# A change to a kernel

A Trainium2 kernel in raw Bass. Each change is traced through the code before it is run; then its result is given, and at the end why.

## The inputs

From the reference program:

~~~python
kernel_name = 'mk_audio_tower_d1_tok_aud1d512_r4_cd9c0c'
~~~

The reference program's inputs, by name, type and shape:

~~~text
x: float32 [4, 20000]
L0_tok_W: float32 [48, 128]
L0_tok_b: float32 [128]
L0_tok_effective_scale: float32 [1]
L0_attn_q_real: float32 [128]
L0_attn_q_imag: float32 [128]
L0_attn_k_real: float32 [128]
L0_attn_k_imag: float32 [128]
L0_attn_v_real: float32 [128]
L0_attn_v_imag: float32 [128]
L0_ffn_W_router: float32 [128, 8]
L0_ffn_W1: float32 [8, 128, 512]
L0_ffn_b1: float32 [8, 512]
L0_ffn_W2: float32 [8, 512, 128]
L0_ffn_b2: float32 [8, 128]
~~~

## The kernel

This version passes the check below. Parts that the changes do not touch are left out, as marked.

~~~python
from contextlib import ExitStack
import numpy as np
import concourse.bass as bass
from concourse import mybir
F32 = mybir.dt.float32
F16 = mybir.dt.float16
BF16 = mybir.dt.bfloat16
I32 = mybir.dt.int32
U32 = mybir.dt.uint32
ALU = mybir.AluOpType
ACT = mybir.ActivationFunctionType
AX = mybir.AxisListType.X
P = 128
B, L = 4, 20000
SEG, STRIDE = 48, 24
N = (L - SEG) // STRIDE + 1
T = -(-N // P)
LAST = N - (T - 1) * P
NP = T * P
KH = N // 2
NT = B * T
E, H = 8, 512
HC = H // P
K = SEG + 1
EPS_LN = 1e-5
MIN_NORM = 1e-15
MAX_NORM = 1.0 - 0.004
S = 2 * P
R = B * N + S
DUMMY = E * R
ROW = P + 2
NS = (2 * B * N + E * (S - 1)) // S
RING = 4
NOWHERE = 16384.0
WC = 512
NCH = 2 * E
GROUPS = [(c * T + a, c * T + z) for c in range(B) for a, z in ((0, 4), (4, T))]
NGR = len(GROUPS)
W_MAX0, W_SCALE, W_SPLIT0 = 0, 11, 12
def build(nc, x, wb, scale1, tables, filters, wr, w1, b1t, w2, b2, out):
    ctx = ExitStack()
    with ctx:
        def sb(name, shape, dt=F32):
            return ctx.enter_context(nc.sbuf_tensor(name, shape, dt))
        def sem(name):
            return ctx.enter_context(nc.semaphore(name))
        ps = ctx.enter_context(nc.psum_tensor("ps", [P, 8, 512], F32))
        def banks(b, cols):
            return ps[:, b:b + -(-cols // 512), :].rearrange("p b c -> p (b c)")[:, 0:cols]
        tab = sb("tab", [P, 4 * P])
        cos_t, sin_t, ident = tab[:, 0:P], tab[:, P:2 * P], tab[:, 2 * P:3 * P]
# ... lines 52 to 55 left out
        wr_sb = sb("wr_sb", [P, E])
        b1_sb = sb("b1_sb", [P, E * HC])
        b2_sb = sb("b2_sb", [P, E])
        wall = sb("wall", [P, NCH + 2, WC])
        raw = [wall[:, k + 2, :] for k in range(NCH)]
# ... lines 61 to 67 left out
        g32 = sb("g32", [P, P])
        cv32 = sb("cv32", [P, P])
# ... lines 70 to 74 left out
        mx_part, mx_all = sb("mx_part", [P, 6]), sb("mx_all", [P, 6])
# ... lines 76 to 80 left out
        own_rows = sb("own_rows", [P, E])
        pick = sb("pick", [P, E, P], BF16)
# ... lines 83 to 86 left out
        bst = sb("bst", [P, T, 6])
        f, frs = sb("f", [P, NT]), sb("frs", [P, NT])
        tmp = sb("tmp", [P, 5, NT])
        half_c, mhalf_c = sb("half_c", [P, T]), sb("mhalf_c", [P, T])
        th = sb("th", [P, 2])
        xn = sb("xn", [P, T, P])
        xTh, xTl = sb("xTh", [P, B * NP], F16), sb("xTl", [P, B * NP], F16)
        yTh, yTl = sb("yTh", [P, B * NP], F16), sb("yTl", [P, B * NP], F16)
# ... lines 95 to 104 left out
        def halves(row):
            return row[:, :, 0:P].bitcast(F16)
# ... lines 107 to 111 left out
        GN = max(z - a for a, z in GROUPS)
# ... lines 113 to 144 left out
        xbuf = nc.dram_tensor("xbuf", [DUMMY + S, ROW], F32, kind="Internal").ap()
        ybuf = nc.dram_tensor("ybuf", [2 * B * N, P], F32, kind="Internal").ap()
        (ld_tab, ld_wb, ld_filt, ld_small, ld_w1, ld_w2, st_out) = map(sem, (
            "ld_tab", "ld_wb", "ld_filt", "ld_small", "ld_w1", "ld_w2", "st_out"))
        ld_seg = [sem(f"ld_seg{b}") for b in range(B)]
        (filt_ready, filt_mm, filt_cp, mx_ready, mx_red, splits_ready, ident_ready, c_mm, cc_ready, c24_ready, c3_mm, pool_c,
         ones_seg, pad_const, w_scaled, wh_ready, wl_ready) = map(sem, (
             "filt_ready", "filt_mm", "filt_cp", "mx_ready", "mx_red", "splits_ready", "ident_ready",
             "c_mm", "cc_ready", "c24_ready", "c3_mm", "pool_c", "ones_seg", "pad_const", "w_scaled", "wh_ready", "wl_ready"))
        (segT_mm, segT_ready, z_mm, z_ready, scale_ready, sq_in, sq_ready, clamp_ready, tanh_ready, var1_ready,
         inv1_ready, f_ready, xn_ready, h_ready, xT_mm, xTh_ready, xTl_ready, y_mm, yh_ready, yl_ready, v_mm,
         v_ready) = map(sem, (
# ... lines 157 to 175 left out
        C_G, C_V, C_R, C_1, C_2, C_B = range(6)
        TAIL = 6
        def route_steps(t):
            first = [g for g, (_, z) in enumerate(GROUPS) if z + TAIL == t]
            second = [g for g, (_, z) in enumerate(GROUPS) if z + TAIL + 1 == t]
            return first, second
        NSTEP = NT + TAIL + 2
        block = ctx.enter_context(nc.Block())
        @block.sync
        def _(sp):
            sp.dma_start(tab[:], tables).then_inc(ld_tab, 16)
            sp.dma_start(filt[:], filters).then_inc(ld_filt, 16)
            for b in range(B):
# ... lines 189 to 191 left out
                if b == 0:
                    sp.wait_ge(ones_seg, 1)
                sp.dma_start(seg[0:LAST, b, T - 1, 0:SEG],
                             bass.AP(tensor=x.tensor, offset=b * L + STRIDE * P * (T - 1),
                                     ap=[[STRIDE, LAST], [1, SEG]])).then_inc(ld_seg[b], 16)
                if b == 0:
                    sp.dma_start(wb_sb[:], wb).then_inc(ld_wb, 16)
                    sp.dma_start(sc_in[:], scale1).then_inc(ld_wb, 16)
                    for dst, src in ((wr_sb, wr), (b1_sb, b1t), (b2_sb, b2)):
                        sp.dma_start(dst[:], src).then_inc(ld_small, 16)
            sp.dma_start(wall[:, 2 + E:2 + 2 * E, :], w2.rearrange("p (k c) -> p k c", c=WC)).then_inc(ld_w2, 16)
            sp.dma_start(wall[:, 2:2 + E, :], w1.rearrange("p (k c) -> p k c", c=WC)).then_inc(ld_w1, 16)
            def store_pad(row0):
                sp.dma_start(xbuf[row0, :].rearrange("(p j) d -> p j d", j=2), pad_row[:])\
                    .then_inc(pads_stored, 16)
            sp.wait_ge(pad_const, 1)
            store_pad(slice(DUMMY, DUMMY + S))
            for g, (a, z) in enumerate(GROUPS):
# ... lines 210 to 215 left out
            def load_rows(i, u, row0):
                n = RING * i + u
                sp.wait_ge(xe_mm, n + 1)
                sp.wait_ge(ix_ready, n + 1)
                sp.wait_ge(wy_ready, n + 1)
                sp.dma_start(xin[:, u % RING, :, :],
                             xbuf[row0, :].rearrange("(p j) d -> p j d", j=2)).then_inc(xin_ready[u % RING], 16)
            def row_of(n):
                return bass.ds(sp.value_load(tab_row[0:1, n], min_val=0, max_val=DUMMY), S)
# ... lines 225 to 232 left out
            def load_results(b):
                src = ybuf[2 * N * b:2 * N * (b + 1), :].rearrange("(n k) d -> n (k d)", k=2)
                dst = yin[b].rearrange("p i k d -> p i (k d)")
                sp.dma_start(dst[:, 0:T - 1, :], src[0:N - LAST, :].rearrange("(i p) d -> p i d", p=P))\
                    .then_inc(yin_ready[b], 16)
                sp.dma_start(dst[0:LAST, T - 1, :], src[N - LAST:N, :]).then_inc(yin_ready[b], 16)
# ... lines 239 to 249 left out
        def _(pool):
            pool.memset(seg[:, :, T - 1, :], 0.0)
            pool.memset(mx_part[:], 0.0)
            pool.drain()
            pool.memset(seg[:, :, :, SEG:K], 1.0).then_inc(ones_seg, 1)
            pool.memset(half_c[:], 0.5)
            pool.memset(mhalf_c[:], -0.5).then_inc(pool_c, 1)
            pool.wait_ge(mx_ready, 1)
            pool.partition_all_reduce(mx_all[:, C_G:C_1], mx_part[:, C_G:C_1], P,
                                      bass.bass_isa.ReduceOp.max).then_inc(mx_red, 1)
            def norm(b):
                c = slice(b * T, (b + 1) * T)
                pool.wait_ge(sq_in, b + 1)
                pool.tensor_tensor(tmp[:, 1, c], tmp[:, 0, c], half_c[:], ALU.pow).then_inc(sq_ready, 1)
            def inverse(b):
                c = slice(b * T, (b + 1) * T)
                pool.wait_ge(var1_ready, b + 1)
                pool.tensor_tensor(tmp[:, 4, c], tmp[:, 3, c], mhalf_c[:], ALU.pow).then_inc(inv1_ready, 1)
            def embed(b):
                c = slice(b * T, (b + 1) * T)
                pool.wait_ge(xn_ready, b + 1)
                pool.tensor_tensor(h[:, c, :], h[:, c, :], f[:, c].unsqueeze(2).broadcast_to([P, T, P]),
                                   ALU.mult).then_inc(h_ready, 1)
            norm(0)
            norm(1)
            inverse(0)
            norm(2)
            inverse(1)
            norm(3)
            inverse(2)
            inverse(3)
            for b in range(B):
                embed(b)
            pool.memset(prob[:, :, N:NP], 0.0)
# ... lines 284 to 298 left out
                for k in range(2):
                    pool.iota(rows[k][:, b * T:b * T + T, ROW - 1], pattern=[[2 * P, T]], base=2 * N * b + k,
                              channel_multiplier=2, **exact)
            pool.tensor_tensor(own_rows[:], ident[:, 0:E], ident[:, E:2 * E], ALU.add)
            pool.drain()
            pool.tensor_tensor(own_rows[:], own_rows[:], ident[:, 2 * E:3 * E], ALU.add)
            pool.drain()
            pool.tensor_copy(pick[:], own_rows[:].unsqueeze(2).broadcast_to([P, E, P]))
            pool.drain().then_inc(pool_c, 1)
            pool.memset(pad_row[:, :, ROW - 1], NOWHERE)
            pool.drain().then_inc(pad_const, 1)
            for free in (xe_mm, ix_ready, wy_ready):
                pool.sem_inc(free, RING)
            for r in range(RING):
                pool.indirect_dma_start(
                    ybuf, bass.IndirectOffsetOnAxis(ap=nowhere[:], axis=0), pad_row[:, 0, 0:P], None,
                    bounds_check=2 * B * N - 1, oob_is_err=False).then_inc(yb_free[r], 16)
            todo = [(g, t, k) for g, (a, z) in enumerate(GROUPS) for t in range(a, z) for k in range(2)]
            def dispatch():
                g, t, k = todo.pop(0)
                if (t, k) == (GROUPS[g][0], 0):
                    pool.wait_ge(slot_ready, g + 1)
                    pool.wait_ge(dup_ready[g], 16)
                pool.indirect_dma_start(
                    xbuf, bass.IndirectOffsetOnAxis(ap=slot[:, k, t:t + 1], axis=0), rows[k][:, t, :], None,
                    bounds_check=DUMMY - 1, oob_is_err=False).then_inc(dispatched, 16)
            for t in range(NT):
# ... lines 326 to 330 left out
                if t == W_MAX0 + 8:
                    pool.wait_ge(mx_ready, 2)
                    pool.partition_all_reduce(mx_all[:, C_1:], mx_part[:, C_1:], P,
                                              bass.bass_isa.ReduceOp.max).then_inc(mx_red, 1)
                for _ in range(2 + t % 2):
                    if GROUPS[todo[0][0]][1] + TAIL + 1 <= t + 1:
# ... lines 337 to 339 left out
            def give_back(i, u):
                n = RING * i + u
                for j in range(2):
                    pool.wait_ge(y_ready, 2 * n + j + 1)
                    pool.sem_inc(y_seen, 1)
                    pool.indirect_dma_start(
                        ybuf, bass.IndirectOffsetOnAxis(ap=ixy[:, u % RING, j:j + 1], axis=0),
                        yb[:, u % RING, j, :], None,
                        bounds_check=2 * B * N - 1, oob_is_err=False).then_inc(yb_free[u % RING], 16)
# ... lines 349 to 353 left out
        def _(act):
            def seg_copy(b):
                act.wait_ge(segT_mm, b + 1)
                if b >= 2:
                    act.wait_ge(z_mm, b - 1)
                nc.scalar.copy(segT[:, b % 2, :], banks(4 * (b % 2), NP)[0:K, :]).then_inc(segT_ready, 1)
            def z_copy(b):
                act.wait_ge(z_mm, b + 1)
                nc.scalar.copy(h[:, b * T:b * T + T, :].rearrange("p t d -> p (t d)"),
                               banks(2, NP)).then_inc(z_ready, 1)
            def tanh_norm(b):
                act.wait_ge(clamp_ready, b + 1)
                nc.scalar.activation(tmp[:, 2, b * T:b * T + T], tmp[:, 1, b * T:b * T + T], ACT.Tanh)\
                    .then_inc(tanh_ready, 1)
            def project(b):
                cols = slice(b * NP, (b + 1) * NP)
                act.wait_ge(xT_mm, b + 1)
                nc.scalar.copy(xTh[:, cols], banks(4, NP)).then_inc(xTh_ready, 1)
                if b + 1 < B:
                    tanh_norm(b + 1)
                act.wait_ge(y_mm, b + 1)
                nc.scalar.copy(yTh[:, cols].rearrange("p (k c) -> p k c", k=2),
                               ps[:, 6:8, 0:NP // 2]).then_inc(yh_ready, 1)
                act.wait_ge(v_mm, b + 1)
                nc.scalar.activation(v32[:, b * T:b * T + T, :].rearrange("p t d -> p (t d)"), banks(0, NP),
                                     ACT.Copy, scale=inv2[:, C_V:C_V + 1]).then_inc(v_ready, 1)
            act.wait_ge(ld_wb, 32)
            nc.scalar.activation(th[:, 0:1], sc_in[:], ACT.Tanh).then_inc(scale_ready, 1)
            seg_copy(0)
            seg_copy(1)
# ... lines 384 to 387 left out
            z_copy(2)
            tanh_norm(0)
            z_copy(3)
            act.wait_ge(splits_ready, 1)
            for b in range(B):
                project(b)
            def softmax_exp(t):
                u = t % 2
                act.wait_ge(nb_ready, t + 1)
                if t >= 2:
                    act.wait_ge(pT_mm, t - 1)
                    act.wait_ge(o_used, t - 1)
                nc.scalar.activation(prob[:, u, 0:N].rearrange("p (k c) -> p k c", k=2),
                                     ps[:, 2 * u:2 * u + 2, 0:KH], ACT.Exp, bias=nbias[:, u:u + 1],
                                     scale=inv_s[:], accum_out=rsum[:, u:u + 1]).then_inc(p_ready, 1)
            softmax_exp(0)
            for t in range(NSTEP):
                m = t - 4
                if 0 <= m < NT:
                    act.wait_ge(x2_ready, m + 1)
                    nc.scalar.copy(halves(rowA)[:, m, 0:P], x2f[:, m % 2, :]).then_inc(x2h_ready, 1)
                m = t - 5
                if 0 <= m < NT:
                    act.wait_ge(x2T_mm, m + 1)
                    nc.scalar.copy(x2T[:, m % 2, :], ps[:, 7, 0:P].bitcast(F16)).then_inc(x2T_ready, 1)
                if t < NT:
                    act.wait_ge(pT_mm, t + 1)
                    if t >= 2:
                        act.wait_ge(o_mm, t - 1)
                    nc.scalar.copy(probT[:, t % 2, :], banks(4, NP)).then_inc(pT_ready, 1)
                if t + 1 < NT:
                    softmax_exp(t + 1)
                if 0 <= m < NT:
                    act.wait_ge(lg_mm, m + 1)
                    nc.scalar.copy(lg[:, m, :], ps[:, 5, NP - 512:NP - 512 + E]).then_inc(lg_ready, 1)
                for g in route_steps(t)[0]:
                    a, z = GROUPS[g]
                    act.wait_ge(d_ready, g + 1)
                    nc.scalar.activation(gate[:, 1, a:z], gate[:, 0, a:z], ACT.Exp,
                                         scale=inv2[:, C_R:C_R + 1]).then_inc(e_ready, 1)
                k = t - W_SPLIT0
                if 0 <= k < NCH:
                    if k == 0:
                        act.wait_ge(w_scaled, 1)
                        act.wait_ge(c_mm, 1)
                    if k >= 2:
                        act.wait_ge(wl_ready, k - 1)
                    c = C_1 if k < E else C_2
                    nc.scalar.activation(w_hi[k], raw[k], ACT.Copy, scale=sc2[:, c:c + 1]).then_inc(wh_ready, 1)
            def take_rows(i, u):
                n = RING * i + u
                act.wait_ge(xe_mm, n + 1 + RING)
                nc.scalar.copy(xeT[:, u % 2, :], ps[:, 4 + u % 2, 0:S].bitcast(F16)).then_inc(xe_ready, 1)
            def high(i, u):
                n = RING * i + u
                for q in range(2):
                    act.wait_ge(hu_ready, 2 * n + q + 1)
                    nc.scalar.copy(huh[:, u % 2, q * 2 * S:(q + 1) * 2 * S],
                                   hu[:, u % 2, q * 2 * S:(q + 1) * 2 * S]).then_inc(huh_ready, 1)
            def weigh(i, u):
                n = RING * i + u
                act.wait_ge(e_mm, n + 1)
                act.wait_ge(wy_ready, n + 1 + RING)
                act.wait_ge(yb_free[u % RING], 32 * (i + u // RING) + 16)
                for j in range(2):
                    nc.scalar.activation(yb[:, u % RING, j, :], ps[:, 6 + u % 2, j * P:(j + 1) * P], ACT.Copy,
                                         scale=wy[:, u % RING, j:j + 1]).then_inc(y_ready, 1)
            take_rows(0, 0)
            take_rows(0, 1)
            high(0, 0)
            act.wait_ge(h_mm, 2)
            take_rows(0, 2)
            high(0, 1)
# ... lines 461 to 467 left out
        def _(dve):
            own = nc.vector
            dve.wait_ge(ld_tab, 16)
            dve.wait_ge(ld_filt, 16)
            own.tensor_scalar(filt[:], filt[:], 1.0 / P, None, ALU.mult)
# ... lines 473 to 478 left out
            for q in range(3):
                own.scalar_tensor_tensor(fa[:, q, :], sin_t, fneg[:, q:q + 1], fa[:, q, :], ALU.mult, ALU.add)
                own.scalar_tensor_tensor(fb[:, q, :], cos_t, filt[:, 2 * q + 1:2 * q + 2], fb[:, q, :],
                                         ALU.mult, ALU.add)
            dve.drain().then_inc(filt_ready, 1)
            own.tensor_copy(identh[:], ident)
            own.tensor_copy(trib[:], tab[:, 3 * P:4 * P]).then_inc(ident_ready, 1)
            dve.wait_ge(filt_mm, 1)
            own.tensor_copy(cqk[:].rearrange("p a c -> p (a c)"), ps[:, 6, 0:2 * P]).then_inc(filt_cp, 1)
            own.tensor_copy(cv32[:], ps[:, 6, 2 * P:3 * P])
            dve.wait_ge(filt_mm, 2)
            own.tensor_copy(g32[:], ps[:, 7, 0:P])
            dve.drain()
            dve.wait_ge(pool_c, 1)
            own.reduce_max(mx_part[:, C_G:C_G + 1], g32[:], AX, apply_absolute_value=True)
            own.reduce_max(mx_part[:, C_V:C_V + 1], cv32[:], AX, apply_absolute_value=True)
            dve.wait_ge(ld_small, 3 * 16)
            own.reduce_max(mx_part[:, C_R:C_R + 1], wr_sb[:], AX, apply_absolute_value=True)
            dve.drain().then_inc(mx_ready, 1)
            def make_scales(c):
                own.tensor_scalar(mx_all[:, c], mx_all[:, c], 2.0 ** -40, None, ALU.max)
                dve.drain()
                bits = mx_all[:, c].bitcast(I32)
                own.tensor_scalar(bits, bits, 0x7F800000, None, ALU.bitwise_and)
                dve.drain()
                own.tensor_scalar(sc2[:, c].bitcast(I32), bits, -1.0, float((254 + 14) << 23), ALU.mult, ALU.add)
                dve.drain()
                own.reciprocal(inv2[:, c], sc2[:, c])
                dve.drain()
            def split(hi, lo, full, c):
                own.tensor_scalar(hi[:], full[:], sc2[:, c:c + 1], None, ALU.mult)
                dve.drain()
                own.scalar_tensor_tensor(lo[:], full[:], sc2[:, c:c + 1], hi[:], ALU.mult, ALU.subtract)
            def stats(b):
                c = slice(b * T, (b + 1) * T)
                dve.wait_ge(z_ready, b + 1)
                for i in range(T):
                    own.bn_stats(bst[:, i, :], h[:, b * T + i, :])
                dve.drain()
                for i in range(T):
                    own.bn_aggr(zmv[:, b * T + i, :], bst[:, i, :])
                dve.drain()
                own.tensor_tensor(tmp[:, 0, c], zmv[:, c, 0], zmv[:, c, 0], ALU.mult)
                dve.drain()
                own.tensor_tensor(tmp[:, 0, c], tmp[:, 0, c], zmv[:, c, 1], ALU.add)
                if b == 0:
                    dve.wait_ge(scale_ready, 1)
                    own.tensor_tensor(th[:, 1:2], th[:, 0:1], th[:, 0:1], ALU.mult)
                dve.drain()
                own.tensor_scalar(tmp[:, 0, c], tmp[:, 0, c], th[:, 1:2], float(P), ALU.mult, ALU.mult)
                dve.drain().then_inc(sq_in, 1)
            def ball(b):
                c = slice(b * T, (b + 1) * T)
                fb_, t1, t2, t3 = f[:, c], tmp[:, 1, c], tmp[:, 2, c], tmp[:, 3, c]
                dve.wait_ge(sq_ready, b + 1)
                own.tensor_copy(fb_, t1)
                dve.drain()
                own.tensor_scalar(t1, t1, MIN_NORM, None, ALU.max)
                dve.drain().then_inc(clamp_ready, 1)
                own.reciprocal(t3, t1)
                dve.wait_ge(tanh_ready, b + 1)
                dve.drain()
                own.tensor_tensor(t2, t2, t3, ALU.mult)
                dve.drain()
                own.tensor_tensor(fb_, fb_, t2, ALU.mult)
                dve.drain()
                own.tensor_scalar(fb_, fb_, MIN_NORM, None, ALU.max)
                dve.drain()
                own.reciprocal(fb_, fb_)
                dve.drain()
                own.tensor_scalar(fb_, fb_, MAX_NORM, 1.0, ALU.mult, ALU.min)
                dve.drain()
                own.scalar_tensor_tensor(fb_, fb_, th[:, 0:1], t2, ALU.mult, ALU.mult)
                dve.drain()
                own.tensor_tensor(t3, fb_, fb_, ALU.mult)
                dve.drain()
                own.tensor_tensor(t3, t3, zmv[:, c, 1], ALU.mult)
                dve.drain()
                own.tensor_scalar(t3, t3, EPS_LN, None, ALU.add)
                dve.drain().then_inc(var1_ready, 1)
            def first_norm(b):
                c = slice(b * T, (b + 1) * T)
                dve.wait_ge(inv1_ready, b + 1)
                own.tensor_tensor(frs[:, c], f[:, c], tmp[:, 4, c], ALU.mult)
                dve.drain()
                if b:
                    dve.wait_ge(xT_mm, b)
                for i in range(T):
                    t = b * T + i
                    own.tensor_scalar(xn[:, i, :], h[:, t, :], zmv[:, t, 0:1], frs[:, t:t + 1],
                                      ALU.subtract, ALU.mult)
                dve.drain().then_inc(xn_ready, 1)
            def low_halves(b):
                cols = slice(b * NP, (b + 1) * NP)
                dve.wait_ge(xTh_ready, b + 1)
                own.tensor_tensor(xTl[:, cols], banks(4, NP), xTh[:, cols], ALU.subtract).then_inc(xTl_ready, 1)
                dve.wait_ge(yh_ready, b + 1)
                own.tensor_tensor(yTl[:, cols].rearrange("p (k c) -> p k c", k=2), ps[:, 6:8, 0:NP // 2],
                                  yTh[:, cols].rearrange("p (k c) -> p k c", k=2), ALU.subtract)\
                   .then_inc(yl_ready, 1)
            stats(0)
            dve.wait_ge(mx_red, 1)
            own.tensor_scalar(mx_all[:, 0:C_1], mx_all[:, 0:C_1], float(P), None, ALU.mult)
            dve.drain()
            make_scales(slice(C_G, C_1))
# ... lines 584 to 586 left out
            split(cvh, cvl, cv32, C_V)
            split(wrh, wrl, wr_sb, C_R)
            dve.drain().then_inc(splits_ready, 1)
            stats(1)
            ball(0)
            stats(2)
            first_norm(0)
            ball(1)
            low_halves(0)
            stats(3)
            first_norm(1)
            ball(2)
            low_halves(1)
            first_norm(2)
            ball(3)
            low_halves(2)
            first_norm(3)
            low_halves(3)
            dve.wait_ge(c_mm, 1)
            own.tensor_tensor(cc[:], ps[:, 2, 0:E], b2_sb[:], ALU.add).then_inc(cc_ready, 1)
            def row_max(t):
                u = t % 2
                dve.wait_ge(s_mm, t + 1)
                own.tensor_reduce(nmax[:, u:u + 1], ps[:, 2 * u:2 * u + 2, 0:KH], mybir.AxisListType.XY, ALU.max)
            def row_bias(t):
                u = t % 2
                own.tensor_scalar(nbias[:, u:u + 1], nmax[:, u:u + 1], inv_s[:], -1.0, ALU.mult, ALU.mult)\
                   .then_inc(nb_ready, 1)
            def bc(ap, n):
                return ap.unsqueeze(2).broadcast_to([P, n, E])
            def tiles_of(a, z):
                if z % T:
                    return [(P, a, z)]
                return [(P, a, z - 1), (LAST, z - 1, z)]
            dve.wait_ge(pool_c, 2)
            row_max(0)
            dve.drain()
# ... lines 624 to 793 left out
            def hidden(i, u, at):
                n = RING * i + u
                for q in range(2):
                    dve.wait_ge(h_mm, 2 * n + q + 1)
                    own.tensor_tensor(
                        hu[:, u % 2, q * 2 * S:(q + 1) * 2 * S].rearrange("p (c n) -> p c n", c=2),
                        ps[:, 2 * (u % 2) + q, :].rearrange("p (c n) -> p c n", c=2),
                        nbs[:, at, 2 * q:2 * q + 2].rearrange("p a c -> p (a c)").unsqueeze(2)
                        .broadcast_to([P, 2, S]),
                        ALU.max).then_inc(hu_ready, 1)
            def low(i, u):
                n = RING * i + u
                for q in range(2):
                    c = slice(q * 2 * S, (q + 1) * 2 * S)
                    dve.wait_ge(huh_ready, 2 * n + q + 1)
                    own.tensor_tensor(hul[:, u % 2, c], hu[:, u % 2, c], huh[:, u % 2, c], ALU.subtract)\
                       .then_inc(hul_ready, 1)
            def take_meta(i, u):
                n = RING * i + u
                dve.wait_ge(xin_ready[u % RING], 16 * (i + u // RING) + 16)
                dve.wait_ge(yb_free[u % RING], 32 * (i + u // RING) + 16)
                own.tensor_copy(ixy[:, u % RING, :], xin[:, u % RING, :, ROW - 1]).then_inc(ix_ready, 1)
                own.tensor_scalar(wy[:, u % RING, :], xin[:, u % RING, :, P], inv12[:], None, ALU.mult)\
                   .then_inc(wy_ready, 1)
# ... lines 818 to 839 left out
        def _(pe):
            mm = nc.tensor.matmul
            def three(out_ap, lhs, rhs):
                (lh, ll), (rh, rl) = lhs, rhs
                mm(out_ap, lh, rh, start=True, stop=False)
                mm(out_ap, lh, rl, start=False, stop=False)
                return mm(out_ap, ll, rh, start=False, stop=True)
            def windows(b):
                pe.wait_ge(ld_seg[b], 32)
                if b >= 2:
                    pe.wait_ge(segT_ready, b - 1)
                for i in range(T):
                    last = nc.tensor.transpose(banks(4 * (b % 2), NP)[0:K, i * P:(i + 1) * P], seg[:, b, i, :],
                                               ident)
                last.then_inc(segT_mm, 1)
            def tokenise(b):
                pe.wait_ge(segT_ready, b + 1)
                if b:
                    pe.wait_ge(z_ready, b)
                for i in range(T):
                    last = mm(banks(2, NP)[:, i * P:(i + 1) * P], segT[:, b % 2, i * P:(i + 1) * P], wb_sb[:],
                              start=True, stop=True)
                last.then_inc(z_mm, 1)
            def project(b):
                c0 = b * NP
                pe.wait_ge(xn_ready, b + 1)
                if b:
                    pe.wait_ge(xTl_ready, b)
                for i in range(T):
                    last = nc.tensor.transpose(banks(4, NP)[:, i * P:(i + 1) * P], xn[:, i, :], ident)
                last.then_inc(xT_mm, 1)
                pe.wait_ge(xTl_ready, b + 1)
                if b:
                    pe.wait_ge(yl_ready, b)
                for k in range(2):
                    cols = slice(c0 + k * (NP // 2), c0 + (k + 1) * (NP // 2))
                    last = three(ps[:, 6 + k, 0:NP // 2], (gh[:], gl[:]), (xTh[:, cols], xTl[:, cols]))
                last.then_inc(y_mm, 1)
                if b:
                    pe.wait_ge(v_ready, b)
                for i in range(T):
                    cols = slice(c0 + i * P, c0 + (i + 1) * P)
                    last = three(banks(0, NP)[:, i * P:(i + 1) * P], (xTh[:, cols], xTl[:, cols]),
                                 (cvh[:], cvl[:]))
                last.then_inc(v_mm, 1)
            pe.wait_ge(filt_ready, 1)
            for q in range(2):
                mm(ps[:, 6, q * P:q * P + P], fa[:, q, :], cos_t, start=True, stop=False)
                mm(ps[:, 6, q * P:q * P + P], fb[:, q, :], sin_t, start=False, stop=True)
            mm(ps[:, 6, 2 * P:3 * P], cos_t, fa[:, 2, :], start=True, stop=False)
            mm(ps[:, 6, 2 * P:3 * P], sin_t, fb[:, 2, :], start=False, stop=True).then_inc(filt_mm, 1)
            pe.wait_ge(ones_seg, 1)
            windows(0)
            pe.wait_ge(filt_cp, 1)
            mm(ps[:, 7, 0:P], cqk[:, 0, :], cqk[:, 1, :], start=True, stop=True).then_inc(filt_mm, 1)
            windows(1)
            pe.wait_ge(ld_wb, 32)
            tokenise(0)
            windows(2)
            tokenise(1)
            windows(3)
            tokenise(2)
            tokenise(3)
            pe.wait_ge(segT_ready, B)
            pe.wait_ge(z_ready, B)
            pe.wait_ge(splits_ready, 1)
            for b in range(B):
                project(b)
                if b == 1:
                    pe.wait_ge(ld_w2, 16)
                    for e in range(E):
                        for c in range(HC):
                            last = mm(ps[:, 2, e:e + 1], raw[E + e][:, c * P:(c + 1) * P],
                                      b1_sb[:, e * HC + c:e * HC + c + 1], start=(c == 0), stop=(c == HC - 1))
                    last.then_inc(c_mm, 1)
            pe.wait_ge(pool_c, 2)
            pe.wait_ge(ident_ready, 1)
            pe.wait_ge(yl_ready, B)
            pe.wait_ge(v_ready, B)
            def scores(t):
                b, u = t // T, t % 2
                q = slice(t * P, (t + 1) * P)
                for k in range(2):
                    keys = slice(b * NP + k * KH, b * NP + (k + 1) * KH)
                    last = three(ps[:, 2 * u + k, 0:KH], (yTh[:, q], yTl[:, q]), (xTh[:, keys], xTl[:, keys]))
                last.then_inc(s_mm, 1)
            scores(0)
            pe.wait_ge(cc_ready, 1)
            scores(1)
            for t in range(NSTEP):
                b, u = t // T, t % 2
                if t < NT:
# ... lines 932 to 936 left out
                    for i in range(T):
                        last = nc.tensor.transpose(banks(4, NP)[:, i * P:(i + 1) * P],
                                                   prob[:, u, i * P:(i + 1) * P], ident)
                    last.then_inc(pT_mm, 1)
                for g in route_steps(t)[1]:
                    a, z = GROUPS[g]
# ... lines 943 to 956 left out
                if 0 <= m < NT:
# ... lines 958 to 962 left out
                    for k in range(2):
                        last = nc.tensor.transpose(ps[:, 7, 0:P].bitcast(F16)[:, k * P:(k + 1) * P],
                                                   halves(rowA)[:, m, k * P:(k + 1) * P], identh[:])
                    last.then_inc(x2T_mm, 1)
                m = t - 5
                if 0 <= m < NT:
# ... lines 969 to 976 left out
                if t < NT:
# ... lines 978 to 983 left out
                    last.then_inc(o_mm, 1)
            pe.wait_ge(c24_ready, 1)
            nc.tensor.transpose(ps[0:3 * E, 0, 0:P], c24[:].rearrange("p a e -> p (a e)"), ident)\
                .then_inc(c3_mm, 1)
            pe.wait_ge(slot_ready, NGR)
            mm(ps[:, 6, 0:E], ones[:], seen[:, NGR, :], start=True, stop=True).then_inc(cnt_mm, 1)
            def turn(i, u):
                n = RING * i + u
                pe.wait_ge(xin_ready[u % RING], 16 * (i + u // RING) + 16)
                for q in range(2):
                    for j in range(2):
                        last = nc.tensor.transpose(
                            ps[:, 4 + u % 2, 0:S].bitcast(F16)[:, q * S + j * P:q * S + (j + 1) * P],
                            xin[:, u % RING, j, 0:P].bitcast(F16)[:, q * P:(q + 1) * P], identh[:])
                last.then_inc(xe_mm, 1)
            def weights_at(e, chunk):
                return e * (2 * WC) + chunk * 2 * WC
            def up(i, u, e):
                n = RING * i + u
                pe.wait_ge(xe_ready, n + 1)
                xh, xl = xeT[:, u % 2, 0:S], xeT[:, u % 2, S:2 * S]
                for c in range(HC):
                    w = weights_at(e, 0) + c * P
                    last = three(ps[:, 2 * (u % 2) + c // 2, (c % 2) * S:(c % 2 + 1) * S],
                                 (wall16[:, bass.ds(w, P)], wall16[:, bass.ds(w + WC, P)]), (xh, xl))
                    if c % 2:
                        last.then_inc(h_mm, 1)
            pick_cols = pick[:].rearrange("p e c -> p (e c)")
            def down(i, u, e):
# ... lines 1013 to 1016 left out
                for c in range(HC):
# ... lines 1018 to 1026 left out
                    for j in range(2):
                        hid = slice(c * S + j * P, c * S + (j + 1) * P)
                        last = mm(y[j], huh[:, u % 2, hid], wlo, start=False, stop=(c == HC - 1 and j == 1))
                last.then_inc(e_mm, 1)
            def expert_of(n):
                return pe.value_load(tab_e[0:1, n], min_val=0, max_val=E - 1)
            pe.wait_ge(table_ready, 1)
            pe.wait_ge(wl_ready, NCH)
            pe.wait_ge(c3_ready, 1)
            e0, e1 = expert_of(slice(0, 1)), expert_of(slice(1, 2))
            turn(0, 0)
            turn(0, 1)
            up(0, 0, e0)
# ... lines 1040 to 1052 left out
def _tables():
    k = np.arange(P)
    a = 2 * np.pi * ((k[:, None] * k[None, :]) % P) / P
    tri = (k[:, None] < k[None, :]).astype(np.float64)
    return np.concatenate([np.cos(a), np.sin(a), np.eye(P), tri], 1).astype(np.float32)
def kernel(**inputs):
# ... lines 1059 to 1075 left out
    aps = [nc.dram_tensor("in_" + k, v.shape, F32, kind="ExternalInput").ap() for k, v in ins.items()]
    out = nc.dram_tensor("out", (B, N, P), F32, kind="ExternalOutput").ap()
# ... lines 1078 to 1081 left out
~~~

## The check

Each version is built for the chip and then run in the instruction-level simulator with its race detector on. The run must end, and the outputs must be finite and agree with the reference within bounds. A version can fail by a data race, a semaphore race, a deadlock, NaN or inf, wrong values, a read of memory that it has not written, or a refusal by the build. The simulator fills memory that was never written with NaN and refuses most reads of bytes that still belong to an earlier tile.

## Change 1, to the kernel above

~~~diff
--- before.py
+++ after.py
@@ -87,7 +87,7 @@
         bst = sb("bst", [P, T, 6])
         f, frs = sb("f", [P, NT]), sb("frs", [P, NT])
         tmp = sb("tmp", [P, 5, NT])
-        half_c, mhalf_c = sb("half_c", [P, T]), sb("mhalf_c", [P, T])
+        half_c, mhalf_c = sb("half_c", [P, NT]), sb("mhalf_c", [P, NT])
         th = sb("th", [P, 2])
         xn = sb("xn", [P, T, P])
         xTh, xTl = sb("xTh", [P, B * NP], F16), sb("xTl", [P, B * NP], F16)
@@ -147,10 +147,10 @@
         (ld_tab, ld_wb, ld_filt, ld_small, ld_w1, ld_w2, st_out) = map(sem, (
             "ld_tab", "ld_wb", "ld_filt", "ld_small", "ld_w1", "ld_w2", "st_out"))
         ld_seg = [sem(f"ld_seg{b}") for b in range(B)]
-        (filt_ready, filt_mm, filt_cp, mx_ready, mx_red, splits_ready, ident_ready, c_mm, cc_ready, c24_ready, c3_mm, pool_c,
+        (filt_ready, filt_mm, filt_cp, mx_ready, mx_red, splits_ready, ident_ready, c_mm, cc_ready, c24_ready, c3_mm, pick_ready, pool_c,
          ones_seg, pad_const, w_scaled, wh_ready, wl_ready) = map(sem, (
              "filt_ready", "filt_mm", "filt_cp", "mx_ready", "mx_red", "splits_ready", "ident_ready",
-             "c_mm", "cc_ready", "c24_ready", "c3_mm", "pool_c", "ones_seg", "pad_const", "w_scaled", "wh_ready", "wl_ready"))
+             "c_mm", "cc_ready", "c24_ready", "c3_mm", "pick_ready", "pool_c", "ones_seg", "pad_const", "w_scaled", "wh_ready", "wl_ready"))
         (segT_mm, segT_ready, z_mm, z_ready, scale_ready, sq_in, sq_ready, clamp_ready, tanh_ready, var1_ready,
          inv1_ready, f_ready, xn_ready, h_ready, xT_mm, xTh_ready, xTl_ready, y_mm, yh_ready, yl_ready, v_mm,
          v_ready) = map(sem, (
@@ -180,6 +180,9 @@
             second = [g for g, (_, z) in enumerate(GROUPS) if z + TAIL + 1 == t]
             return first, second
         NSTEP = NT + TAIL + 2
+        SETS = ((0, 1), (1, 2), (2, B))
+        def cols_of(q):
+            return slice(SETS[q][0] * T, SETS[q][1] * T)
         block = ctx.enter_context(nc.Block())
         @block.sync
         def _(sp):
@@ -254,30 +257,28 @@
             pool.memset(seg[:, :, :, SEG:K], 1.0).then_inc(ones_seg, 1)
             pool.memset(half_c[:], 0.5)
             pool.memset(mhalf_c[:], -0.5).then_inc(pool_c, 1)
-            pool.wait_ge(mx_ready, 1)
-            pool.partition_all_reduce(mx_all[:, C_G:C_1], mx_part[:, C_G:C_1], P,
-                                      bass.bass_isa.ReduceOp.max).then_inc(mx_red, 1)
-            def norm(b):
-                c = slice(b * T, (b + 1) * T)
-                pool.wait_ge(sq_in, b + 1)
-                pool.tensor_tensor(tmp[:, 1, c], tmp[:, 0, c], half_c[:], ALU.pow).then_inc(sq_ready, 1)
-            def inverse(b):
-                c = slice(b * T, (b + 1) * T)
-                pool.wait_ge(var1_ready, b + 1)
-                pool.tensor_tensor(tmp[:, 4, c], tmp[:, 3, c], mhalf_c[:], ALU.pow).then_inc(inv1_ready, 1)
+            def norm(q):
+                c = cols_of(q)
+                pool.wait_ge(sq_in, q + 1)
+                pool.tensor_tensor(tmp[:, 1, c], tmp[:, 0, c], half_c[:, c], ALU.pow).then_inc(sq_ready, 1)
+            def inverse(q):
+                c = cols_of(q)
+                pool.wait_ge(var1_ready, q + 1)
+                pool.tensor_tensor(tmp[:, 4, c], tmp[:, 3, c], mhalf_c[:, c], ALU.pow).then_inc(inv1_ready, 1)
             def embed(b):
                 c = slice(b * T, (b + 1) * T)
                 pool.wait_ge(xn_ready, b + 1)
                 pool.tensor_tensor(h[:, c, :], h[:, c, :], f[:, c].unsqueeze(2).broadcast_to([P, T, P]),
                                    ALU.mult).then_inc(h_ready, 1)
             norm(0)
+            pool.wait_ge(mx_ready, 1)
+            pool.partition_all_reduce(mx_all[:, C_G:C_1], mx_part[:, C_G:C_1], P,
+                                      bass.bass_isa.ReduceOp.max).then_inc(mx_red, 1)
+            inverse(0)
             norm(1)
-            inverse(0)
+            inverse(1)
             norm(2)
-            inverse(1)
-            norm(3)
             inverse(2)
-            inverse(3)
             for b in range(B):
                 embed(b)
             pool.memset(prob[:, :, N:NP], 0.0)
@@ -299,11 +300,6 @@
                 for k in range(2):
                     pool.iota(rows[k][:, b * T:b * T + T, ROW - 1], pattern=[[2 * P, T]], base=2 * N * b + k,
                               channel_multiplier=2, **exact)
-            pool.tensor_tensor(own_rows[:], ident[:, 0:E], ident[:, E:2 * E], ALU.add)
-            pool.drain()
-            pool.tensor_tensor(own_rows[:], own_rows[:], ident[:, 2 * E:3 * E], ALU.add)
-            pool.drain()
-            pool.tensor_copy(pick[:], own_rows[:].unsqueeze(2).broadcast_to([P, E, P]))
             pool.drain().then_inc(pool_c, 1)
             pool.memset(pad_row[:, :, ROW - 1], NOWHERE)
             pool.drain().then_inc(pad_const, 1)
@@ -313,6 +309,12 @@
                 pool.indirect_dma_start(
                     ybuf, bass.IndirectOffsetOnAxis(ap=nowhere[:], axis=0), pad_row[:, 0, 0:P], None,
                     bounds_check=2 * B * N - 1, oob_is_err=False).then_inc(yb_free[r], 16)
+            pool.tensor_tensor(own_rows[:], ident[:, 0:E], ident[:, E:2 * E], ALU.add)
+            pool.drain()
+            pool.tensor_tensor(own_rows[:], own_rows[:], ident[:, 2 * E:3 * E], ALU.add)
+            pool.drain()
+            pool.tensor_copy(pick[:], own_rows[:].unsqueeze(2).broadcast_to([P, E, P]))
+            pool.drain().then_inc(pick_ready, 1)
             todo = [(g, t, k) for g, (a, z) in enumerate(GROUPS) for t in range(a, z) for k in range(2)]
             def dispatch():
                 g, t, k = todo.pop(0)
@@ -361,19 +363,18 @@
                 act.wait_ge(z_mm, b + 1)
                 nc.scalar.copy(h[:, b * T:b * T + T, :].rearrange("p t d -> p (t d)"),
                                banks(2, NP)).then_inc(z_ready, 1)
-            def tanh_norm(b):
-                act.wait_ge(clamp_ready, b + 1)
-                nc.scalar.activation(tmp[:, 2, b * T:b * T + T], tmp[:, 1, b * T:b * T + T], ACT.Tanh)\
+            def tanh_norm(q):
+                act.wait_ge(clamp_ready, q + 1)
+                nc.scalar.activation(tmp[:, 2, cols_of(q)], tmp[:, 1, cols_of(q)], ACT.Tanh)\
                     .then_inc(tanh_ready, 1)
-            def project(b):
-                cols = slice(b * NP, (b + 1) * NP)
+            def x_high(b):
                 act.wait_ge(xT_mm, b + 1)
-                nc.scalar.copy(xTh[:, cols], banks(4, NP)).then_inc(xTh_ready, 1)
-                if b + 1 < B:
-                    tanh_norm(b + 1)
+                nc.scalar.copy(xTh[:, b * NP:(b + 1) * NP], banks(4, NP)).then_inc(xTh_ready, 1)
+            def y_high(b):
                 act.wait_ge(y_mm, b + 1)
-                nc.scalar.copy(yTh[:, cols].rearrange("p (k c) -> p k c", k=2),
+                nc.scalar.copy(yTh[:, b * NP:(b + 1) * NP].rearrange("p (k c) -> p k c", k=2),
                                ps[:, 6:8, 0:NP // 2]).then_inc(yh_ready, 1)
+            def values(b):
                 act.wait_ge(v_mm, b + 1)
                 nc.scalar.activation(v32[:, b * T:b * T + T, :].rearrange("p t d -> p (t d)"), banks(0, NP),
                                      ACT.Copy, scale=inv2[:, C_V:C_V + 1]).then_inc(v_ready, 1)
@@ -388,9 +389,18 @@
             z_copy(2)
             tanh_norm(0)
             z_copy(3)
+            tanh_norm(1)
             act.wait_ge(splits_ready, 1)
-            for b in range(B):
-                project(b)
+            x_high(0)
+            y_high(0)
+            x_high(1)
+            tanh_norm(2)
+            values(0)
+            for b in range(1, B):
+                y_high(b)
+                if b + 1 < B:
+                    x_high(b + 1)
+                values(b)
             def softmax_exp(t):
                 u = t % 2
                 act.wait_ge(nb_ready, t + 1)
@@ -485,16 +495,6 @@
             own.tensor_copy(trib[:], tab[:, 3 * P:4 * P]).then_inc(ident_ready, 1)
             dve.wait_ge(filt_mm, 1)
             own.tensor_copy(cqk[:].rearrange("p a c -> p (a c)"), ps[:, 6, 0:2 * P]).then_inc(filt_cp, 1)
-            own.tensor_copy(cv32[:], ps[:, 6, 2 * P:3 * P])
-            dve.wait_ge(filt_mm, 2)
-            own.tensor_copy(g32[:], ps[:, 7, 0:P])
-            dve.drain()
-            dve.wait_ge(pool_c, 1)
-            own.reduce_max(mx_part[:, C_G:C_G + 1], g32[:], AX, apply_absolute_value=True)
-            own.reduce_max(mx_part[:, C_V:C_V + 1], cv32[:], AX, apply_absolute_value=True)
-            dve.wait_ge(ld_small, 3 * 16)
-            own.reduce_max(mx_part[:, C_R:C_R + 1], wr_sb[:], AX, apply_absolute_value=True)
-            dve.drain().then_inc(mx_ready, 1)
             def make_scales(c):
                 own.tensor_scalar(mx_all[:, c], mx_all[:, c], 2.0 ** -40, None, ALU.max)
                 dve.drain()
@@ -510,7 +510,6 @@
                 dve.drain()
                 own.scalar_tensor_tensor(lo[:], full[:], sc2[:, c:c + 1], hi[:], ALU.mult, ALU.subtract)
             def stats(b):
-                c = slice(b * T, (b + 1) * T)
                 dve.wait_ge(z_ready, b + 1)
                 for i in range(T):
                     own.bn_stats(bst[:, i, :], h[:, b * T + i, :])
@@ -518,25 +517,27 @@
                 for i in range(T):
                     own.bn_aggr(zmv[:, b * T + i, :], bst[:, i, :])
                 dve.drain()
+            def squares(q):
+                c = cols_of(q)
                 own.tensor_tensor(tmp[:, 0, c], zmv[:, c, 0], zmv[:, c, 0], ALU.mult)
                 dve.drain()
                 own.tensor_tensor(tmp[:, 0, c], tmp[:, 0, c], zmv[:, c, 1], ALU.add)
-                if b == 0:
+                if q == 0:
                     dve.wait_ge(scale_ready, 1)
                     own.tensor_tensor(th[:, 1:2], th[:, 0:1], th[:, 0:1], ALU.mult)
                 dve.drain()
                 own.tensor_scalar(tmp[:, 0, c], tmp[:, 0, c], th[:, 1:2], float(P), ALU.mult, ALU.mult)
                 dve.drain().then_inc(sq_in, 1)
-            def ball(b):
-                c = slice(b * T, (b + 1) * T)
+            def ball(q):
+                c = cols_of(q)
                 fb_, t1, t2, t3 = f[:, c], tmp[:, 1, c], tmp[:, 2, c], tmp[:, 3, c]
-                dve.wait_ge(sq_ready, b + 1)
+                dve.wait_ge(sq_ready, q + 1)
                 own.tensor_copy(fb_, t1)
                 dve.drain()
                 own.tensor_scalar(t1, t1, MIN_NORM, None, ALU.max)
                 dve.drain().then_inc(clamp_ready, 1)
                 own.reciprocal(t3, t1)
-                dve.wait_ge(tanh_ready, b + 1)
+                dve.wait_ge(tanh_ready, q + 1)
                 dve.drain()
                 own.tensor_tensor(t2, t2, t3, ALU.mult)
                 dve.drain()
@@ -557,10 +558,12 @@
                 own.tensor_scalar(t3, t3, EPS_LN, None, ALU.add)
                 dve.drain().then_inc(var1_ready, 1)
             def first_norm(b):
-                c = slice(b * T, (b + 1) * T)
-                dve.wait_ge(inv1_ready, b + 1)
-                own.tensor_tensor(frs[:, c], f[:, c], tmp[:, 4, c], ALU.mult)
-                dve.drain()
+                q = [q for q, (a, _) in enumerate(SETS) if a == b]
+                if q:
+                    dve.wait_ge(inv1_ready, q[0] + 1)
+                    own.tensor_tensor(frs[:, cols_of(q[0])], f[:, cols_of(q[0])], tmp[:, 4, cols_of(q[0])],
+                                      ALU.mult)
+                    dve.drain()
                 if b:
                     dve.wait_ge(xT_mm, b)
                 for i in range(T):
@@ -568,15 +571,32 @@
                     own.tensor_scalar(xn[:, i, :], h[:, t, :], zmv[:, t, 0:1], frs[:, t:t + 1],
                                       ALU.subtract, ALU.mult)
                 dve.drain().then_inc(xn_ready, 1)
-            def low_halves(b):
+            def x_low(b):
                 cols = slice(b * NP, (b + 1) * NP)
                 dve.wait_ge(xTh_ready, b + 1)
                 own.tensor_tensor(xTl[:, cols], banks(4, NP), xTh[:, cols], ALU.subtract).then_inc(xTl_ready, 1)
+            def y_low(b):
+                cols = slice(b * NP, (b + 1) * NP)
                 dve.wait_ge(yh_ready, b + 1)
                 own.tensor_tensor(yTl[:, cols].rearrange("p (k c) -> p k c", k=2), ps[:, 6:8, 0:NP // 2],
                                   yTh[:, cols].rearrange("p (k c) -> p k c", k=2), ALU.subtract)\
                    .then_inc(yl_ready, 1)
             stats(0)
+            squares(0)
+            own.tensor_copy(cv32[:], ps[:, 6, 2 * P:3 * P])
+            dve.wait_ge(filt_mm, 2)
+            own.tensor_copy(g32[:], ps[:, 7, 0:P])
+            dve.drain()
+            dve.wait_ge(pool_c, 1)
+            own.reduce_max(mx_part[:, C_G:C_G + 1], g32[:], AX, apply_absolute_value=True)
+            own.reduce_max(mx_part[:, C_V:C_V + 1], cv32[:], AX, apply_absolute_value=True)
+            dve.wait_ge(ld_small, 3 * 16)
+            own.reduce_max(mx_part[:, C_R:C_R + 1], wr_sb[:], AX, apply_absolute_value=True)
+            dve.drain().then_inc(mx_ready, 1)
+            ball(0)
+            stats(1)
+            squares(1)
+            first_norm(0)
             dve.wait_ge(mx_red, 1)
             own.tensor_scalar(mx_all[:, 0:C_1], mx_all[:, 0:C_1], float(P), None, ALU.mult)
             dve.drain()
@@ -587,21 +607,20 @@
             split(cvh, cvl, cv32, C_V)
             split(wrh, wrl, wr_sb, C_R)
             dve.drain().then_inc(splits_ready, 1)
-            stats(1)
-            ball(0)
+            x_low(0)
+            ball(1)
             stats(2)
-            first_norm(0)
-            ball(1)
-            low_halves(0)
             stats(3)
+            squares(2)
             first_norm(1)
+            y_low(0)
+            x_low(1)
             ball(2)
-            low_halves(1)
-            first_norm(2)
-            ball(3)
-            low_halves(2)
-            first_norm(3)
-            low_halves(3)
+            y_low(1)
+            for b in range(2, B):
+                first_norm(b)
+                x_low(b)
+                y_low(b)
             dve.wait_ge(c_mm, 1)
             own.tensor_tensor(cc[:], ps[:, 2, 0:E], b2_sb[:], ALU.add).then_inc(cc_ready, 1)
             def row_max(t):
@@ -860,58 +879,67 @@
                     last = mm(banks(2, NP)[:, i * P:(i + 1) * P], segT[:, b % 2, i * P:(i + 1) * P], wb_sb[:],
                               start=True, stop=True)
                 last.then_inc(z_mm, 1)
-            def project(b):
-                c0 = b * NP
+            def turn_x(b):
                 pe.wait_ge(xn_ready, b + 1)
                 if b:
                     pe.wait_ge(xTl_ready, b)
                 for i in range(T):
                     last = nc.tensor.transpose(banks(4, NP)[:, i * P:(i + 1) * P], xn[:, i, :], ident)
                 last.then_inc(xT_mm, 1)
+            def qk(b):
                 pe.wait_ge(xTl_ready, b + 1)
                 if b:
                     pe.wait_ge(yl_ready, b)
                 for k in range(2):
-                    cols = slice(c0 + k * (NP // 2), c0 + (k + 1) * (NP // 2))
+                    cols = slice(b * NP + k * (NP // 2), b * NP + (k + 1) * (NP // 2))
                     last = three(ps[:, 6 + k, 0:NP // 2], (gh[:], gl[:]), (xTh[:, cols], xTl[:, cols]))
                 last.then_inc(y_mm, 1)
+            def values(b):
                 if b:
                     pe.wait_ge(v_ready, b)
                 for i in range(T):
-                    cols = slice(c0 + i * P, c0 + (i + 1) * P)
+                    cols = slice(b * NP + i * P, b * NP + (i + 1) * P)
                     last = three(banks(0, NP)[:, i * P:(i + 1) * P], (xTh[:, cols], xTl[:, cols]),
                                  (cvh[:], cvl[:]))
                 last.then_inc(v_mm, 1)
+            pe.wait_ge(ones_seg, 1)
+            pe.wait_ge(ld_tab, 16)
+            windows(0)
             pe.wait_ge(filt_ready, 1)
             for q in range(2):
                 mm(ps[:, 6, q * P:q * P + P], fa[:, q, :], cos_t, start=True, stop=False)
                 mm(ps[:, 6, q * P:q * P + P], fb[:, q, :], sin_t, start=False, stop=True)
             mm(ps[:, 6, 2 * P:3 * P], cos_t, fa[:, 2, :], start=True, stop=False)
             mm(ps[:, 6, 2 * P:3 * P], sin_t, fb[:, 2, :], start=False, stop=True).then_inc(filt_mm, 1)
-            pe.wait_ge(ones_seg, 1)
-            windows(0)
+            pe.wait_ge(ld_wb, 32)
+            tokenise(0)
+            windows(1)
             pe.wait_ge(filt_cp, 1)
             mm(ps[:, 7, 0:P], cqk[:, 0, :], cqk[:, 1, :], start=True, stop=True).then_inc(filt_mm, 1)
-            windows(1)
-            pe.wait_ge(ld_wb, 32)
-            tokenise(0)
+            tokenise(1)
             windows(2)
-            tokenise(1)
             windows(3)
             tokenise(2)
             tokenise(3)
             pe.wait_ge(segT_ready, B)
             pe.wait_ge(z_ready, B)
+            turn_x(0)
             pe.wait_ge(splits_ready, 1)
-            for b in range(B):
-                project(b)
-                if b == 1:
-                    pe.wait_ge(ld_w2, 16)
-                    for e in range(E):
-                        for c in range(HC):
-                            last = mm(ps[:, 2, e:e + 1], raw[E + e][:, c * P:(c + 1) * P],
-                                      b1_sb[:, e * HC + c:e * HC + c + 1], start=(c == 0), stop=(c == HC - 1))
-                    last.then_inc(c_mm, 1)
+            qk(0)
+            values(0)
+            turn_x(1)
+            pe.wait_ge(ld_w2, 16)
+            for e in range(E):
+                for c in range(HC):
+                    last = mm(ps[:, 2, e:e + 1], raw[E + e][:, c * P:(c + 1) * P],
+                              b1_sb[:, e * HC + c:e * HC + c + 1], start=(c == 0), stop=(c == HC - 1))
+            last.then_inc(c_mm, 1)
+            qk(1)
+            values(1)
+            for b in range(2, B):
+                turn_x(b)
+                qk(b)
+                values(b)
             pe.wait_ge(pool_c, 2)
             pe.wait_ge(ident_ready, 1)
             pe.wait_ge(yl_ready, B)
@@ -1033,6 +1061,7 @@
             pe.wait_ge(table_ready, 1)
             pe.wait_ge(wl_ready, NCH)
             pe.wait_ge(c3_ready, 1)
+            pe.wait_ge(pick_ready, 1)
             e0, e1 = expert_of(slice(0, 1)), expert_of(slice(1, 2))
             turn(0, 0)
             turn(0, 1)
~~~

### Trace

1. The hunks, in order.
 - `half_c`, `mhalf_c` grow from [P, T] to [P, NT].
 - A new semaphore `pick_ready` is added, in the names and in the strings.
 - `SETS = ((0, 1), (1, 2), (2, B))` and `cols_of(q)` are new.
 - Pool: `norm` and `inverse` go by set; `norm(0)` moves ahead of the `mx_ready` wait and the all-reduce.
 - Pool: the `own_rows`/`pick` block moves after the `yb_free` DMAs and raises `pick_ready`.
 - ACT: `project` splits into `x_high`, `y_high`, `values`; `tanh_norm` goes by set; `tanh_norm(1)` now stands before `x_high(0)`.
 - DVE: the `cv32`/`g32`/`mx_part` block moves after `squares(0)`; `stats` loses its tail to `squares(q)`; `ball` goes by set; `low_halves` splits into `x_low`, `y_low`; the driver order is new.
 - PE: `project` splits into `turn_x`, `qk`, `values`; windows, filter products and tokenise are reordered; a `pick_ready` wait is added.

2. Sizes. N = 19952 // 24 + 1 = 832, T = 7, LAST = 64, NP = 896, NT = 28. `cols_of(0)` = 0:7, `cols_of(1)` = 7:14, `cols_of(2)` = 14:28. `half_c[:, c]` is at most 28 wide, inside [P, 28], and matches `tmp[:, 0, c]`. Growth is 2 × 21 × 4 = 168 bytes per partition. The semaphore tuple and the string list both gain `pick_ready` between `c3_mm` and `pool_c`, so the names map correctly.

3. `pick`. Does its reader still wait? It used to precede the second increment of `pool_c`. Its printed reader is `pick_cols`, within the expert phase, and `pe.wait_ge(pick_ready, 1)` precedes `e0, e1 = ...` and the first `up`. Pool raises `pick_ready` on a drain after `tensor_copy(pick[:], ...)`. The wait is in place. `ident` is an input already loaded long before. Part of `down` is left out; no reader of `pick` ahead of that wait is printed.

4. `half_c`. Is its memset ordered before `norm(0)` reads it? Before the change, Pool waited on `mx_ready`, which DVE raised after `dve.wait_ge(pool_c, 1)`, so the memset was complete. Now `norm(0)` waits only for `sq_in` 1. DVE's `squares(0)` precedes its printed wait on `pool_c`, and the chain back through `z_ready`, `z_mm` and `windows(0)` reaches only `ones_seg`, raised before the `half_c` memset. No drain stands between. The memset and the read touch the same partitions, so each Q7 core reads what that core wrote; the Trainium skill states the stale-read hazard for partitions a different core wrote. Nothing printed therefore orders this pair by semaphore, while the hardware hazard described does not cover it. It stays a possible race report. `mhalf_c` is different: `inverse(0)` follows the `mx_ready` wait, which carries `pool_c`.

5. PE front end. `windows(0)` now also waits `ld_tab` for `ident`, which `filt_ready` used to imply. `tokenise(0)` needs `segT_ready` 1; `windows(1)` writes banks 4 and 5, free at that time. `tokenise(1)` needs `segT_ready` 2 and `z_ready` 1. `windows(2)` and `windows(3)` need `segT_ready` 1 and 2. `tokenise(2)` needs `segT_ready` 3 and `z_ready` 2; `tokenise(3)` needs 4 and 3. ACT's four lines between `seg_copy(1)` and `z_copy(2)` are left out; the natural alternation of z and segment copies serves this order. `filt_cp` comes from DVE before `stats(0)`, so it does not wait on PE beyond `filt_mm` 1.

6. Banks 6 and 7. `cv32` and `g32` are now copied after `squares(0)`. PE's next write there is `qk(0)`, after `splits_ready`, which DVE raises after the copies and splits. The delay overwrites nothing.

7. First set across engines. DVE: `stats(0)`, `squares(0)` (`sq_in` 1), maxima (`mx_ready` 1), `ball(0)`. Pool: `norm(0)` gives `sq_ready` 1, then the all-reduce gives `mx_red` 1. In `ball(0)` DVE raises `clamp_ready` to 1 and waits `tanh_ready` 1. ACT reaches `tanh_norm(0)` after `z_copy(2)`, which needs `z_mm` 3; that depends on no DVE step beyond `filt_cp`. ACT gives `tanh_ready` 1, DVE raises `var1_ready` 1, and Pool's `inverse(0)` gives `inv1_ready` 1. `stats(1)`, `squares(1)` and `first_norm(0)` follow: `sq_in` 2, `xn_ready` 1. The first set goes through.

8. Second set. After `tanh_norm(0)` ACT runs `z_copy(3)` and then `tanh_norm(1)`, whose first line is `act.wait_ge(clamp_ready, q + 1)`, that is `clamp_ready` ≥ 2. Who brings it to 2? The only increment is in `ball`: `dve.drain().then_inc(clamp_ready, 1)`. `ball(0)` gave 1; `ball(1)` gives 2.
 DVE order after the splits is `dve.drain().then_inc(splits_ready, 1)`, `x_low(0)`, `ball(1)`. `x_low(0)` begins with `dve.wait_ge(xTh_ready, b + 1)`, that is 1. The only increment of `xTh_ready` is in ACT's `x_high`. ACT's printed order is `tanh_norm(1)`, `act.wait_ge(splits_ready, 1)`, `x_high(0)`.
 So ACT stands at `clamp_ready` ≥ 2 with value 1, before `x_high(0)`; DVE stands at `xTh_ready` ≥ 1 with value 0, before `ball(1)`. Could another engine raise either? Pool only raises `sq_ready` and `inv1_ready` here; PE raises `xT_mm` through `turn_x(0)`. Neither touches the two semaphores. Each stream runs its waits in program order, so the cycle is closed on every schedule.

9. State of the others then. PE has done `turn_x(0)`, passes `splits_ready`, and stops in `qk(0)` at `xTl_ready` 1, which `x_low(0)` would raise. Pool has run `norm(1)` if `sq_in` is 2, and stops in `inverse(1)` at `var1_ready` 2. Both wait downstream of the same cycle. The earlier order had `tanh_norm(b + 1)` inside ACT's `project`, after the `xTh_ready` increment, with `ball(1)` ahead of `low_halves(0)` on DVE, so neither side closed a loop.

10. Remaining places. The third set is consistent alone: `tanh_norm(2)` follows `x_high(1)` on ACT, while DVE's `x_low(1)` precedes `ball(2)`, so `xTh_ready` 2 is raised first. `bst` is reused by `stats(3)` only after the drain that ends `stats(2)`. `c_mm` uses bank 2 after `z_ready` 4, free then.

11. Weighing. The hang between `tanh_norm(1)` on ACT and `x_low(0)` on DVE follows from printed lines and holds for any timing. The `half_c` read lies earlier in the run, but it is a same-engine, same-core pair on a FIFO queue and is only possibly reported as a race. The forecast is a deadlock, with that race report as the lesser alternative.

Verdict before the run: it deadlocks (chance of passing: 2 in 100).

### Result

The version failed with a data race.

~~~text
RaceCondition: Single-core race (core 0)
READ(half_c) without proper synchronization with prior op WRITE(half_c) which is Pool instruction #8, but this READ is only synchronized with Pool instructions through #7.
Prior Instruction I-362 :  PL Memset out=[dt.float32@half_c_set:[[28, 128], [1, 28]]] mode=Const constant=1056964608 
Current Instruction I-365 :  PL TensorTensor wait:S[sq_in]>=1 out=[dt.float32@tmp_set+28:[[140, 128], [1, 7]]] in=[dt.float32@tmp_set:[[140, 128], [1, 7]], dt.float32@half_c_set:[[28, 128], [1, 7]]] op=AluOpType.pow  update:S[sq_ready]++1
~~~

## Trying a fix

Step 4 found it: Pool #8 is I-362, the `half_c` memset; I-365 is `norm(0)`, whose `sq_in` ≥ 1 covers Pool only through #7. A drain before `norm(0)` serves both constants. Step 8's separate cycle also needs `ball(1)` ahead of `x_low(0)`.

~~~diff
--- before.py
+++ after.py
@@ -258,4 +258,5 @@
             pool.memset(half_c[:], 0.5)
             pool.memset(mhalf_c[:], -0.5).then_inc(pool_c, 1)
+            pool.drain()
             def norm(q):
                 c = cols_of(q)
@@ -608,6 +609,6 @@
             split(wrh, wrl, wr_sb, C_R)
             dve.drain().then_inc(splits_ready, 1)
+            ball(1)
             x_low(0)
-            ball(1)
             stats(2)
             stats(3)
~~~

The drain completes both constant memsets before `norm(0)` and changes no count. With `ball(1)` first, `clamp_ready` reaches 2, ACT raises `tanh_ready` to 2 and goes on to `x_high(0)`, so `x_low(0)` can pass; the later sets follow in order. The remaining risk lies in left-out lines, such as ACT's four copies before `z_copy(2)` or a buffer shared under another name. A pass is likely. Chance of passing: 83 in 100.

The patched version passed the check.

The run confirms that both hunks together pass, though not on a chip. The drain orders the `half_c` write before its read, which removes the reported race; since each Q7 core reads only what it wrote there, that hunk mainly satisfies the checker, while the `ball(1)` swap removes the hang that a chip would meet. No run tested the `ball(1)` swap alone, so it is not proven by itself. The forecast's "ACT's four copies before `z_copy(2)`" guesses at lines left out: the reader is shown only that four lines are missing.

## Why change 1 failed

The deciding rule comes from the message: Pool program order alone does not order this write and read. In the passing kernel `pool.wait_ge(mx_ready, 1)` stood before `norm(0)`, and DVE raised `mx_ready` only after waiting for `pool_c`, which followed both memsets.

Both operands start at partition 0, so each Q7 core reads only partitions that it wrote. The Trainium skill's GPSIMD page states its stale-read hazard for a different core's writes, so on that account only the checker objects. No chip was run.

The trace in hindsight. Step 4 found the pair and the missing semaphore, then let a hardware argument weaken it: "It stays a possible race report". It assumed, unchecked, that core sharing also decides what the checker reports. The code hinted otherwise: this kernel places `pool.drain()` between dependent Pool operations, as around `own_rows[:]`, where the same partitions are written and read.

Step 11 then ranked wrongly. It called the race "only possibly reported" and put the hang first, although it noted that the `half_c` read "lies earlier in the run". Pool reaches `norm(0)` once `sq_in` is 1, which requires neither `ball(0)` nor `x_low(0)`. `ball(0)` itself waits for the `sq_ready` that `norm(0)` raises, so the race is met on every schedule before ACT and DVE can lock in that cycle.

The hang of step 8 follows from the printed order of `tanh_norm(1)`, `x_high(0)`, `x_low(0)` and `ball(1)`. No run showed it alone. The patched version does not have it, since `ball(1)` stands ahead of `x_low(0)`.

To carry over. When a Pool read moves ahead of a semaphore wait, follow the remaining waits back to the exact Pool instruction they cover, and count a write after that one, with no drain between it and the read, as an unordered pair for the checker even on the same engine and partitions. Rank it against a hang by which one the streams reach first.
